# A change to a kernel

A Trainium2 kernel in raw Bass. Each change is traced through the code before it is run; then its result is given, and at the end why.

## The inputs

From the reference program:

~~~python
kernel_name = 'mk_metaformer_d4_conv_nchw256_r4_5ba5d0'
~~~

The reference program's inputs, by name, type and shape:

~~~text
x: float32 [8, 64, 16, 16]
L0_conv_qkv_w: float32 [192, 64, 1, 1]
L0_conv_qkv_b: float32 [192]
L0_conv_dw3_w: float32 [192, 1, 3, 3]
L0_conv_dw3_b: float32 [192]
L0_conv_pw3_w: float32 [192, 24, 1, 1]
L0_conv_pw3_b: float32 [192]
L0_conv_dw5_w: float32 [192, 1, 5, 5]
L0_conv_dw5_b: float32 [192]
L0_conv_pw5_w: float32 [192, 24, 1, 1]
L0_conv_pw5_b: float32 [192]
L0_conv_proj_w: float32 [64, 192, 1, 1]
L0_conv_proj_b: float32 [64]
L0_ffn_gate_w: float32 [64, 8]
L0_ffn_gate_b: float32 [8]
L0_ffn_W1: float32 [8, 64, 128]
L0_ffn_b1: float32 [8, 128]
L0_ffn_W2: float32 [8, 128, 64]
L0_ffn_b2: float32 [8, 64]
L1_conv_w1: float32 [64, 64, 3, 3]
L1_conv_b1: float32 [64]
L1_conv_w2: float32 [72, 64, 3, 3]
L1_conv_b2: float32 [72]
L1_conv_wd: float32 [64, 64, 3, 3]
L1_ffn_attention_mask: float32 [8, 1, 1, 1024]
L1_ffn_wr: float32 [64, 1]
L1_ffn_br: float32 [1]
L1_ffn_w1: float32 [64, 256]
L1_ffn_b1: float32 [256]
L1_ffn_w2: float32 [256, 64]
L1_ffn_b2: float32 [64]
L2_conv_weight: float32 [256, 64]
L2_conv_bias: float32 [256]
L2_ffn_Wr: float32 [64, 8]
L2_ffn_br: float32 [8]
L2_ffn_W1: float32 [8, 64, 64]
L2_ffn_b1: float32 [8, 64]
L2_ffn_g1: float32 [8, 64]
L2_ffn_be1: float32 [8, 64]
L2_ffn_m1: float32 [8, 64]
L2_ffn_v1: float32 [8, 64]
L2_ffn_W2: float32 [8, 64, 64]
L2_ffn_b2: float32 [8, 64]
L2_ffn_g2: float32 [8, 64]
L2_ffn_be2: float32 [8, 64]
L2_ffn_m2: float32 [8, 64]
L2_ffn_v2: float32 [8, 64]
L2_ffn_Wo: float32 [8, 64, 64]
L2_ffn_bo: float32 [8, 64]
L3_conv_w_in: float32 [64, 1, 3, 3]
L3_conv_b_in: float32 [64]
L3_conv_w_red: float32 [16, 64]
L3_conv_b_red: float32 [16]
L3_conv_w_span: float32 [9, 16]
L3_conv_b_span: float32 [9]
L3_conv_w_out: float32 [64, 1, 3, 3]
L3_conv_b_out: float32 [64]
L3_ffn_gate_w: float32 [64, 8]
L3_ffn_gate_b: float32 [8]
L3_ffn_w1: float32 [8, 64, 256]
L3_ffn_b1: float32 [8, 256]
L3_ffn_w2: float32 [8, 256, 64]
L3_ffn_b2: float32 [8, 64]
~~~

## The kernel

This version passes the check below. Parts that the changes do not touch are left out, as marked.

~~~python
from contextlib import ExitStack
import concourse.bass as bass
import numpy as np
from concourse import mybir
ALU = mybir.AluOpType
ACT = mybir.ActivationFunctionType
F32 = mybir.dt.float32
BF16 = mybir.dt.bfloat16
FP16 = mybir.dt.float16
I32 = mybir.dt.int32
AX = mybir.AxisListType
P = 128
B, C, H, W = 8, 64, 16, 16
NB = B // 2
PIX = H * W
COLS = NB * PIX
HC = COLS // 2
TILES = B * PIX // P
PITCH, PW = H + 2, W + 4
PROWS = 2 + NB * PITCH
AROWS = (NB - 1) * PITCH + H
E = 8
HD = 8
SCALES = 3
SAMPLES = 36
CG = 16
FH0, FH1, FH3 = 128, 256, 256
CAP = -(-5 * B * PIX // (4 * E))
TOPK = PIX // 2 - 1
GSCALE = 4096.0
BIG = 1.0e30
# ... lines 32 to 38 stand in the diff
     ("qidx", 2), ("wd", 5 * C)],
    [("wr1", 2), ("br1", 1), ("before1", 2 * PIX), ("w1_1", 2 * FH1), ("b1_1", 2), ("w2_1", 2 * C), ("b2_1", 1)],
    [("ssw", 4 * P), ("ssb", 4)],
    [("wr2", E), ("br2", E), ("w1_2", E * P), ("w2_2", E * P), ("wo_2", E * P), ("bn1", 5 * E),
     ("bn2", 5 * E), ("bo2", P)],
    [("dwi", 9), ("dbi", 1), ("red", 32), ("bred", 1), ("span", 9 * P), ("dwo", 9), ("dbo", 1)],
    [("gate3", 2 * E), ("gb3", E), ("tri", P), ("w1_3", E * FH3), ("b1_3", E * 2), ("w2_3", E * 2 * C), ("b2_3", C)],
]
AT = {}
WIDTH = []
for _n, _s in enumerate(SECTIONS):
    _at = 0
# ... lines 51 to 54 left out
def build(nc, x_dram, packs, out_dram):
    with ExitStack() as ctx:
        def sb(name, shape, dt=F32, where=None):
            return (where or ctx).enter_context(nc.sbuf_tensor(name, shape, dt))
        def sem(name):
            return ctx.enter_context(nc.semaphore(name))
# ... lines 61 to 68 left out
        def bank(n, cols=512):
            return PS[:, n * 512:n * 512 + cols]
        def wt(name, a=0, n=None, p0=0, p1=P):
            s, at, cols = AT[name]
            n = cols - a if n is None else n
            return wsb[s][p0:p1, at + a:at + a + n]
        x_in = sem("x_in")
        w_in = [sem(f"w_in{n}") for n in range(len(SECTIONS))]
        stored = sem("stored")
        ln_centered, ln_squared, ln_var, ln_sd, ln_rstd, ln_spread, ln_placed, ln_done = (sem(n) for n in (
            "ln_centered", "ln_squared", "ln_var", "ln_sd", "ln_rstd", "ln_spread", "ln_placed", "ln_done"))
        dve_step = sem("dve_step")
        act_step = sem("act_step")
        pool_step = sem("pool_step")
# ... lines 83 to 85 left out
        def after(eng, ins):
            steps["dve"] += 1
            ins.then_inc(dve_step, 1)
            eng.wait_ge(dve_step, steps["dve"])
        def after_act(eng, ins):
            steps["act"] += 1
            ins.then_inc(act_step, 1)
            eng.wait_ge(act_step, steps["act"])
        def after_pool(eng, ins):
            steps["pool"] += 1
            ins.then_inc(pool_step, 1)
            eng.wait_ge(pool_step, steps["pool"])
        def ln_pe(pe, n):
            for h in range(2):
                pe.matmul(bank(h), wt("center"), X[:, h * HC:(h + 1) * HC], start=True, stop=True).then_inc(ln_centered, 1)
            for h in range(2):
                pe.wait_ge(ln_squared, 2 * n + h + 1)
                for q in range(4):
                    mm = pe.matmul(bank(2 + h, P)[32 * q:32 * q + 32, :], wt("mean32"), SQ[:, h * HC + q * P:h * HC + (q + 1) * P],
                                   start=True, stop=True, tile_position=(0, 32 * q))
# ... lines 106 to 112 left out
        def ln_act(act, n, eps):
# ... lines 114 to 116 left out
            for h in range(2):
                act.wait_ge(ln_var, 2 * n + h + 1)
                act.activation(SD[:, h * P:(h + 1) * P], bank(2 + h, P), ACT.Sqrt, bias=wt(eps)).then_inc(ln_sd, 1)
        def ln_dve(dve, n, out_of):
# ... lines 121 to 124 left out
            for h in range(2):
                c = slice(h * P, (h + 1) * P)
                dve.wait_ge(ln_sd, 2 * n + h + 1)
                dve.reciprocal(SD[:, c], SD[:, c]).then_inc(ln_rstd, 1)
            for h in range(2):
# ... lines 130 to 132 left out
                dve.tensor_tensor(o, o, view(bank(2 + h)), ALU.mult).then_inc(ln_done, 1)
# ... lines 134 to 137 left out
        def pair(pad, h, dy, dx):
            r0 = 2 * h * PITCH + dy
            if r0 + 2 * PITCH <= PROWS:
                v = pad[:, r0:r0 + 2 * PITCH, dx:dx + W].rearrange("p (b r) w -> p b r w", b=2)
                return v[:, :, 0:H, :]
            v = pad[:, r0 - (PITCH - H):r0 + 2 * PITCH - (PITCH - H), dx:dx + W].rearrange("p (b r) w -> p b r w", b=2)
            return v[:, :, PITCH - H:PITCH, :]
        def acc_images(acc, h):
            r0 = 2 * h * PITCH
            if r0 + 2 * PITCH <= AROWS:
                return acc[:, r0:r0 + 2 * PITCH, :].rearrange("p (b r) w -> p b r w", b=2)[:, :, 0:H, :]
            r0 -= PITCH - H
            return acc[:, r0:r0 + 2 * PITCH, :].rearrange("p (b r) w -> p b r w", b=2)[:, :, PITCH - H:PITCH, :]
        def tok(t):
            bh, r = t // (2 * NB), t % (2 * NB)
            return slice(C * bh, C * bh + C), slice(r * P, (r + 1) * P)
        with ExitStack() as sctx, nc.Block() as block:
            QKVP = [sb(f"QKVP{j}", [P, PROWS, PW], F32, sctx) for j in range(3)]
            D5 = [sb(f"D5_{j}", [P, AROWS, W], F32, sctx) for j in range(3)]
            D3 = [sb(f"D3_{j}", [P, COLS], F32, sctx) for j in range(3)]
# ... lines 158 to 171 stand in the diff
                for g in range(2):
                    sp.dma_start(X[C * g:C * g + C, :].rearrange("c (b p) -> c b p", b=NB), xv[g]).then_inc(x_in, 16)
                for n in range(3):
                    load_weights(sp, n)
            @block.gpsimd
            def _(pool):
                for j in range(3):
                    pool.memset(QKVP[j][:, :, :], 0.0).then_inc(padded, 1)
                pool.memset(KV[:, :, :, :, 256:257], 1.0).then_inc(ones_set, 1)
                pool.wait_ge(w_in[0], 16)
# ... lines 182 to 192 stand in the diff
                pe.wait_ge(w_in[0], 16)
                ln_pe(pe, 0)
                pe.wait_ge(w_in[1], 16)
                qbank = [4, 5, 6, 7, 2, 3]
                for j in range(3):
                    for h in range(2):
                        if j == 0 or (j, h) == (2, 0):
                            pe.wait_ge(ln_done, 2 if j else h + 1)
                        pe.matmul(bank(qbank[2 * j + h]), wt("wq3", j * P, P), Y[:, h * HC:(h + 1) * HC],
                                  start=True, stop=True).then_inc(qkv_ps, 1)
                def kv_group(s, g):
# ... lines 204 to 206 left out
                    for i in range(2):
# ... lines 208 to 212 left out
                        else:
                            for j in range(3):
                                r0 = g * PITCH + i * (H // 2)
                                src = D3[j][:, cc] if s == 1 else D5[j][:, r0:r0 + H // 2, :].rearrange("p r w -> p (r w)")
                                mm = pe.matmul(o, src, wt("pwkv", ((s - 1) * 3 + j) * 2 * P, 2 * P),
                                               start=(j == 0), stop=(j == 2))
                    mm.then_inc(kv_ps, 1)
                def vk(s):
                    pe.wait_ge(kv_ready, 4 * s + 4)
                    if s == 0:
                        pe.wait_ge(ones_set, 1)
                    for bp in range(2):
# ... lines 225 to 249 stand in the diff
                            pe.wait_ge(q_ready, 3 + h)
                        for j in range(3):
                            src = D3[j][:, h * HC:(h + 1) * HC] if s == 1 else acc_images(D5[j], h)
                            mm = pe.matmul(bank(4 + h), wt("pwq", ((s - 1) * 3 + j) * P, P), src,
                                           start=(j == 0), stop=(j == 2))
                        mm.then_inc(q_ps, 1)
                for g in range(4):
                    kv_group(0, g)
                pe.wait_ge(qkv_in, 6)
                pe.wait_ge(diag, 27)
                for j in range(3):
                    for h in range(2):
                        for m in range(9):
                            mm = pe.matmul(bank(qbank[2 * j + h]), DG[:, j * 9 + m, :],
                                           pair(QKVP[j], h, 1 + m // 3, 1 + m % 3), start=(m == 0), stop=(m == 8))
                        mm.then_inc(dw3_ps, 1)
                pe.wait_ge(d3_ready, 6)
                vk(0)
# ... lines 268 to 283 stand in the diff
                                       start=(s == 0), stop=(s == SCALES - 1))
                    mm.then_inc(proj_ps, 1)
            @block.scalar
            def _(act):
                qbank = [4, 5, 6, 7, 2, 3]
                act.wait_ge(w_in[0], 16)
                ln_act(act, 0, "epsc")
                act.wait_ge(w_in[1], 16)
                act.wait_ge(padded, 3)
                for j in range(3):
                    for h in range(2):
                        act.wait_ge(qkv_ps, 2 * j + h + 1)
                        src = bank(qbank[2 * j + h])
                        if j == 0:
# ... lines 298 to 303 stand in the diff
                                       bias=wt("db3", j, 1)).then_inc(d3_ready, 1)
                def queries(s):
                    for h in range(2):
# ... lines 307 to 323 stand in the diff
                ln_dve(dve, 0, flat)
                dve.wait_ge(w_in[1], 16)
                def kv_bias(s):
                    for g in range(NB):
                        n = 4 * s + g
                        dve.wait_ge(kv_ps, n + 1)
                        bias = wt("bkv", s * 2 * P, 2 * P).rearrange("p (o c) -> p o c", o=1).broadcast_to([P, 2, 2 * P])
                        dve.tensor_tensor(KV[:, s, g, :, 0:2 * P], bank(n % 2).rearrange("p (t c) -> p t c", t=2), bias,
                                          ALU.add).then_inc(kv_biased, 1)
                def mask_vk(s):
                    for bp in range(2):
                        n = 2 * s + bp
# ... lines 336 to 375 stand in the diff
                    dve.wait_ge(proj_ps, h + 1)
                    dve.scalar_tensor_tensor(out=X[:, c], in0=bank(h), scalar=wt("bproj"), in1=X[:, c],
                                             op0=ALU.add, op1=ALU.add)
        def softmax_dve(dve, LG, RED, n, exps, k, summed):
            mx = RED[:, 0:n].rearrange("p (t o) -> p t o", o=1)
            after(dve, dve.tensor_reduce(RED[:, 0:n], LG[:, :, :], AX.X, ALU.max))
            dve.tensor_tensor(LG[:, :, :], LG[:, :, :], mx.broadcast_to([P, n, E]), ALU.subtract).then_inc(exps, 1)
            dve.wait_ge(summed, k)
            after(dve, dve.tensor_reduce(RED[:, 0:n], LG[:, :, :], AX.X, ALU.add))
            after(dve, dve.reciprocal(RED[:, 0:n], RED[:, 0:n]))
            after(dve, dve.tensor_tensor(LG[:, :, :], LG[:, :, :], mx.broadcast_to([P, n, E]), ALU.mult))
        def rank_dve(dve, PR, CMP, CMP2, RANK):
# ... lines 388 to 393 left out
            after(dve, dve.tensor_tensor(CMP2[:, :, :, :], CMP2[:, :, :, :], low, ALU.mult))
            after(dve, dve.tensor_tensor(CMP[:, :, :, :], CMP[:, :, :, :], CMP2[:, :, :, :], ALU.add))
            after(dve, dve.tensor_reduce(RANK[:, :, :], CMP[:, :, :, :], AX.X, ALU.add))
        with ExitStack() as sctx, nc.Block() as block:
            LG = sb("LG", [P, TILES, E], F32, sctx)
# ... lines 399 to 409 left out
            g_ps, g_exp, g_sum, cw_ready, cwt_ps, cwt_in, hid_ps, hid_in, bc_ps, hs_ready, hs_used, f0_ps, cast0, cwt3_ps = (
                sem(n) for n in ("g_ps", "g_exp", "g_sum", "cw_ready", "cwt_ps", "cwt_in", "hid_ps", "hid_in",
                                 "bc_ps", "hs_ready", "hs_used", "f0_ps", "cast0", "cwt3_ps"))
            CH = 4
            zeroed = sem("zeroed")
# ... lines 415 to 422 left out
            def _(pe):
                ln_pe(pe, 1)
                pe.wait_ge(w_in[2], 16)
                for r in range(TILES // 2):
                    pe.wait_ge(ln_done, 3 + r // NB)
# ... lines 428 to 471 left out
            def _(act):
# ... lines 473 to 477 left out
                for q in range(4):
                    act.wait_ge(cwt_ps, q + 1)
                    act.activation(CWT[0:E, q * HC:(q + 1) * HC], bank(q)[0:E, :], ACT.Copy).then_inc(cwt_in, 1)
                for q in range(2):
                    act.wait_ge(cwt3_ps, q + 1)
                    act.activation(CWT3[0:3 * E, q * 1024:(q + 1) * 1024], bank(4 + q).bitcast(BF16)[0:3 * E, :], ACT.Copy).then_inc(cwt_in, 1)
                for n in range(E * CH):
# ... lines 485 to 487 left out
                    act.activation(HID[:, n % 2, :], bank(2 + n % 3), ACT.Gelu, bias=wt("b1_0", n // CH, 1)).then_inc(hid_in, 1)
            @block.vector
            def _(dve):
# ... lines 491 to 496 left out
                for bh in range(2):
                    gb = wt("gb0").rearrange("p (o e) -> p o e", o=1).broadcast_to([P, 8, E])
                    raw = bank(4, TILES * E).rearrange("p (r h e) -> p h r e", h=2, e=E)
                    ins = dve.tensor_tensor(LG[:, 8 * bh:8 * bh + 8, :], raw[:, bh], gb, ALU.add)
# ... lines 501 to 504 left out
                dve.tensor_tensor(LG[:, :, :], LG[:, :, :], RANK[:, :, :], ALU.mult).then_inc(cw_ready, 1)
# ... lines 506 to 511 left out
                for n in range(E * CH):
# ... lines 513 to 516 left out
                    dve.tensor_tensor(HS[:, n % 4, :], bank(5 + n % 3), HID[:, n % 2, :], ALU.mult).then_inc(hs_ready, 1)
# ... lines 518 to 521 left out
        with ExitStack() as sctx, nc.Block() as block:
# ... lines 523 to 527 left out
            GX = sb("GX", [P, 2, 2, NB, 4, P], FP16, sctx)
# ... lines 529 to 532 left out
            WC = sb("WC", [P, SAMPLES, TILES, 4], F32, sctx)
# ... lines 534 to 537 left out
            BC = sb("BC", [P, 2, 2048], FP16, sctx)
            OH = sb("OH", [P, 2, 2, 2048], FP16, sctx)
            U = [a[:, :].rearrange("p (t k c) -> p t k c", t=TILES, k=4) for a in (SQ, SD)]
            V1 = sb("V1", [P, TILES, 2, CG], F32, sctx)
            VAL = sb("VAL", [P, 2, TILES, 8, CG], F32, sctx)
            (y_pad, c1_ps, h_in, h_pad, c2_ps, gx_ps, gx_hi, gx_done, idx_ready, cast1, idxt_ps, idxt_in, bcx_ps, bcx_in,
             oh_ready, oh_used, ga_ps, u_ready, u_used, val_ready, vt_ps, vt_in, dc_ps, xs_ready) = (
                sem("s3_" + n) for n in ("y_pad", "c1_ps", "h_in", "h_pad", "c2_ps", "gx_ps", "gx_hi", "gx_done", "idx_ready",
# ... lines 546 to 566 left out
            def _(pe):
# ... lines 568 to 576 left out
                for n in range(2 * NB):
                    bl, qh = n // 2, n % 2
                    if n >= 4:
                        pe.wait_ge(gx_done, n - 3)
                    for k in range(4):
                        r0 = bl * PITCH + 2 + qh * (H // 2) + k // 2
                        src = XS[k % 2][:, r0:r0 + H // 2, :].rearrange("p r w -> p (r w)")
# ... lines 584 to 586 left out
                pe.wait_ge(gx_done, 2 * NB)
                for g in range(NB):
                    for i in range(2):
                        for m in range(9):
                            r0 = g * PITCH + i * (H // 2) + 1 + m // 3
                            src = HS3[m % 3][:, r0:r0 + H // 2, :].rearrange("p r w -> p (r w)")
# ... lines 593 to 610 left out
                def gather(s):
                    g = s // 9
                    pe.wait_ge(oh_ready, s + 1)
                    for half in range(2):
                        if s >= 2:
                            pe.wait_ge(u_ready, s - 1)
                        for i in range(8):
                            t = 8 * half + i
                            o = bank(4 + 2 * (s % 2) + half)[:, i * 64:(i + 1) * 64]
                            for qh in range(2):
                                for part in range(2):
                                    src = GX[:, part, qh, i // 2, :, half * C + g * CG:half * C + (g + 1) * CG]
# ... lines 623 to 625 left out
                def contract(ch):
# ... lines 627 to 629 left out
                    for q in range(4):
# ... lines 631 to 633 left out
                        for i in range(4):
                            src = VAL[:, ch % 2, 4 * q + i, 0:ns, :].rearrange("p s c -> p (s c)")
# ... lines 636 to 656 left out
            def _(act):
# ... lines 658 to 660 left out
                for h in range(2):
                    act.wait_ge(c1_ps, h + 1)
                    for k in range(3):
                        a, b = max(0, 1 - k), min(W, W + 1 - k)
                        act.activation(pair(HS3[k], h, 2, 0)[:, :, :, a:b], images(bank(4 + h))[:, :, :, a + k - 1:b + k - 1],
                                       ACT.Identity, bias=wt("c1b")).then_inc(h_in, 1)
                for n in range(2 * NB):
                    bl, qh = n // 2, n % 2
                    act.wait_ge(gx_ps, n + 1)
                    act.activation(GX[:, 0, qh, bl, :, :], bank(n % 4).rearrange("p (k c) -> p k c", k=4), ACT.Copy,
                                   scale=GSCALE).then_inc(gx_hi, 1)
                for q in range(2):
                    act.wait_ge(idxt_ps, q + 1)
                    act.activation(IDXT[:, q * 1024:(q + 1) * 1024], bank(6 + q).bitcast(FP16)[0:SAMPLES, :], ACT.Copy).then_inc(idxt_in, 1)
                def spread(s):
                    for q in range(2):
# ... lines 677 to 680 left out
                        act.activation(BC[:, s % 2, q * 1024:(q + 1) * 1024], PS[:, 1024:2048], ACT.Copy).then_inc(bcx_in, 1)
                def evac(ch):
                    rows = P if ch < 4 else 64
                    for q in range(4):
                        act.wait_ge(vt_ps, 4 * ch + q + 1)
                        act.activation(VTA[0:rows, ch, q * 512:(q + 1) * 512], bank(1)[0:rows, :], ACT.Copy).then_inc(vt_in, 1)
# ... lines 687 to 694 left out
            def _(dve):
# ... lines 696 to 699 left out
                for k in range(2):
                    dve.tensor_copy(XS[k][:, :, :], YP[:, :, 2 + k:2 + k + W]).then_inc(xs_ready, 1)
# ... lines 702 to 704 left out
                for n in range(2 * NB):
                    bl, qh = n // 2, n % 2
# ... lines 707 to 710 left out
                bias = wt("c2b").rearrange("p (o q k) -> p o q k", o=1, q=1).broadcast_to([P, 2, 2, 72])
                for g in range(NB):
                    dve.wait_ge(c2_ps, g + 1)
                    o = PY[:, :, :].rearrange("p (h r) k -> p h r k", h=2)[:, :, 2 * g:2 * g + 2, :]
                    ins = dve.tensor_tensor(o, bank(g, 288).rearrange("p (r h k) -> p h r k", r=2, h=2), bias, ALU.add)
# ... lines 716 to 733 left out
                for k in range(4):
                    wy = (U0, U1)[k // 2][:, :, 0:36].rearrange("p t s -> p s t")
                    wx = (U0, U1)[k % 2][:, :, 36:72].rearrange("p t s -> p s t")
                    ins = dve.scalar_tensor_tensor(out=WC[:, :, :, k], in0=wy, scalar=1.0 / GSCALE, in1=wx, op0=ALU.mult, op1=ALU.mult)
                after(dve, ins)
                def compare(s):
# ... lines 740 to 742 left out
                    for qh in range(2):
                        ins = dve.tensor_scalar(OH[:, s % 2, qh, :], BC[:, s % 2, :], wt("qidx", qh, 1), None, ALU.is_equal)
                    ins.then_inc(oh_ready, 1)
                def weigh(s):
# ... lines 747 to 749 left out
                    for half in range(2):
                        o = U[s % 2][:, 8 * half:8 * half + 8, :, :].rearrange("p t k c -> p (t k) c")
                        src = bank(4 + 2 * (s % 2) + half).rearrange("p (k c) -> p k c", c=CG)
                        w = WC[:, s, 8 * half:8 * half + 8, :].rearrange("p t (k o) -> p (t k) o", o=1).broadcast_to([P, 32, CG])
                        ins = dve.tensor_tensor(o, src, w, ALU.mult)
                    ins.then_inc(u_ready, 1)
# ... lines 756 to 764 left out
        with ExitStack() as sctx, nc.Block() as block:
            WCOL = sb("WCOL", [P, TILES], F32, sctx)
            WSEL = sb("WSEL", [P, TILES], F32, sctx)
            CNT = sb("CNT", [P, 2, TILES], F32, sctx)
            JUNK = sb("JUNK", [P, 2, TILES, PIX], F32, sctx)
            DIAG = sb("DIAG", [P, TILES, P], F32, sctx)
# ... lines 771 to 773 left out
            w_ps, dg_ready, row_ps, dg2_ready, wm_ps, wm_in, hid_ps, hid_in, hid_used, f_ps = (sem("s4_" + n) for n in (
# ... lines 775 to 780 left out
            def _(pe):
                ln_pe(pe, 3)
                pe.wait_ge(w_in[4], 16)
                for r in range(TILES // 2):
                    pe.wait_ge(ln_done, 7 + r // NB)
                    mm = pe.matmul(bank(4)[:, r * 2:(r + 1) * 2], Y[:, r * P:(r + 1) * P], wt("wr1"), start=True, stop=True)
                mm.then_inc(w_ps, 1)
                for q in range(4):
                    pe.wait_ge(dg_ready, q + 1)
                    pe.matmul(bank(q), wt("ones"), DIAG[:, 4 * q:4 * q + 4, :], start=True, stop=True).then_inc(row_ps, 1)
# ... lines 791 to 815 left out
            def _(act):
                ln_act(act, 3, "epst")
                act.wait_ge(w_in[4], 16)
                for bp in range(2):
                    act.wait_ge(wm_ps, bp + 1)
                    act.activation(WMB[:, bp * HC:(bp + 1) * HC], bank(6 + bp), ACT.Copy).then_inc(wm_in, 1)
                for n, (bh, bp, m) in enumerate(UNITS):
# ... lines 823 to 825 left out
                    act.activation(HID[:, n % 4, :], bank(2 + n % 2), ACT.Gelu_apprx_tanh, bias=wt("b1_1", m, 1)).then_inc(hid_in, 1)
            @block.vector
            def _(dve):
# ... lines 829 to 831 left out
                for bh in range(2):
                    raw = bank(4, TILES).rearrange("p (r h) -> p h r", h=2)
                    ins = dve.tensor_scalar(WCOL[:, 8 * bh:8 * bh + 8], raw[:, bh], wt("br1"), None, ALU.add)
                after(dve, ins)
                for t in range(TILES):
                    ins = dve.tensor_scalar(DIAG[:, t, :], wt("ident"), WCOL[:, t:t + 1], None, ALU.mult)
                    if t % 4 == 3:
                        ins.then_inc(dg_ready, 1)
                for t in range(TILES):
# ... lines 841 to 843 left out
                    ins = dve.scalar_tensor_tensor(out=JUNK[:, 1, t, :], in0=row, scalar=WCOL[:, t:t + 1],
# ... lines 845 to 850 left out
                for t in range(TILES):
                    ins = dve.tensor_scalar(DIAG2[:, t, :], wt("ident"), WSEL[:, t:t + 1], None, ALU.mult)
                ins.then_inc(dg2_ready, 1)
# ... lines 854 to 861 left out
        with ExitStack() as sctx, nc.Block() as block:
            GATES = [sb(f"GATE{k}", [P, COLS], F32, sctx) for k in range(4)]
            ST = sb("ST", [P, COLS], F32, sctx)
            gate_ps, gate_in = sem("s5_gate_ps"), sem("s5_gate_in")
# ... lines 866 to 880 left out
            def _(act):
                ln_act(act, 4, "epsc")
                act.wait_ge(w_in[5], 16)
                for k in range(4):
                    for h in range(2):
                        act.wait_ge(gate_ps, 2 * k + h + 1)
                        act.activation(GATES[k][:, h * HC:(h + 1) * HC], bank(gbank[2 * k + h]), ACT.Sigmoid,
                                       bias=wt("ssb", k, 1)).then_inc(gate_in, 1)
# ... lines 889 to 902 left out
        with ExitStack() as sctx, nc.Block() as block:
            SUM = sb("SUM", [P, PIX], F32, sctx)
            LG = sb("LG2", [P, 2, E], F32, sctx)
# ... lines 906 to 909 left out
            BNS = [sb(f"BNS{i}", [P, E], F32, sctx) for i in range(2)]
            BNT = [sb(f"BNT{i}", [P, E], F32, sctx) for i in range(2)]
# ... lines 912 to 914 left out
            (bn_sd, bn_done, sum_done, g_ps, g_exp, g_sum, g_ready, wt_ps, wt_in, wb_ps, wb_in, a_ps, a_in, b_ps, b_in, weighted,
             c_done, f_ps) = (sem("s6_" + n) for n in (
# ... lines 917 to 965 left out
            def _(act):
                ln_act(act, 5, "epst")
                act.wait_ge(w_in[6], 16)
                for i in range(2):
                    act.activation(BNS[i][:, :], wt(f"bn{i + 1}", 4 * E, E), ACT.Sqrt, bias=wt("epsb")).then_inc(bn_sd, 1)
# ... lines 971 to 973 left out
                act.activation(WT[:, :], bank(5)[0:E, 0:PIX], ACT.Copy).then_inc(wt_in, 1)
                for q in range(4):
                    act.wait_ge(wb_ps, q + 1)
                    act.activation(WB[:, 2 * q:2 * q + 2, :], bank(4 + q).rearrange("p (e n) -> p e n", e=2), ACT.Copy).then_inc(wb_in, 1)
                act.wait_ge(bn_done, 1)
                def relu1(n):
# ... lines 980 to 982 left out
                    act.activation(H1[:, n % 2, :], bank(2 + n % 2), ACT.Relu, bias=BNT[0][:, n // 2:n // 2 + 1],
                                   scale=BNS[0][:, n // 2:n // 2 + 1]).then_inc(a_in, 1)
                def relu2(n):
# ... lines 986 to 988 left out
                    act.activation(H2[:, n % 2, :], bank(4 + n % 2), ACT.Relu, bias=BNT[1][:, n // 2:n // 2 + 1],
                                   scale=BNS[1][:, n // 2:n // 2 + 1]).then_inc(b_in, 1)
# ... lines 991 to 996 left out
            def _(dve):
                ln_dve(dve, 5, flat)
                dve.wait_ge(ln_done, 12)
                dve.tensor_reduce(SUM[:, :], Y[:, :].rearrange("p (b n) -> p n b", b=NB), AX.X, ALU.add).then_inc(sum_done, 1)
# ... lines 1001 to 1003 left out
                for i in range(2):
# ... lines 1005 to 1009 left out
                    ins = dve.tensor_tensor(BNT[i][:, :], BNT[i][:, :], wt(name, 2 * E, E), ALU.add)
                ins.then_inc(bn_done, 1)
# ... lines 1012 to 1018 left out
                for n in range(NU):
# ... lines 1020 to 1023 left out
                    dve.tensor_tensor(H2W[:, n % 2, :].rearrange("p (b n) -> p b n", b=2),
                                      H2[:, n % 2, :].rearrange("p (b n) -> p b n", b=2), w, ALU.mult).then_inc(weighted, 1)
# ... lines 1026 to 1029 left out
        with ExitStack() as sctx, nc.Block() as block:
# ... lines 1031 to 1035 left out
            y_pad, pads, diag, ones_set, z_ps, z_in, r_ps, r_in, k_ps, k_used, o_ready, o_ps = (sem("s7_" + n) for n in (
# ... lines 1037 to 1043 left out
            def _(pool):
# ... lines 1045 to 1048 left out
                for i, name in enumerate(("dwi", "dwo")):
                    for m in range(9):
                        pool.tensor_scalar(DGI[:, 9 * i + m, :], wt("ident"), wt(name, m, 1), None, ALU.mult).then_inc(diag, 1)
# ... lines 1052 to 1078 left out
            def _(act):
# ... lines 1080 to 1082 left out
                for h in range(2):
                    act.wait_ge(z_ps, h + 1)
                    act.activation(pair(ZP, h, 2, 2), images(bank(4 + h)), ACT.Identity, bias=wt("dbi")).then_inc(z_in, 1)
                for h in range(2):
                    act.wait_ge(r_ps, h + 1)
                    act.activation(R[0:32, h * HC:(h + 1) * HC], bank(6 + h)[0:32, :], ACT.Relu, bias=wt("bred", 0, 1, 0, 32)).then_inc(r_in, 1)
            @block.vector
            def _(dve):
# ... lines 1091 to 1096 left out
                for n in range(18):
# ... lines 1098 to 1101 left out
                    dve.tensor_tensor(images(o), images(bank(n % 4)), pair(ZP, h, 1 + k // 3, 1 + k % 3), ALU.mult).then_inc(k_used, 1)
# ... lines 1103 to 1111 left out
        with ExitStack() as sctx, nc.Block() as block:
            LG = sb("LG8", [P, TILES, E], F32, sctx)
# ... lines 1114 to 1118 left out
            TOT = sb("TOT", [P, 3, TILES, E], F32, sctx)
            GATE = sb("GATE8", [P, 2, TILES], F32, sctx)
            DIAG = sb("DIAG8", [P, TILES, P], F32, sctx)
# ... lines 1122 to 1127 left out
            (g_ps, g_exp, g_sum, oh_ready, cum_ps, nm_ready, t_ps, t_in, yu_in, scale_ready, sc_ps, sc_in, hid_ps, hid_in_a, hid_in_v,
             hid_used, f_ps) = (sem("s8_" + n) for n in (
# ... lines 1130 to 1133 left out
            zeroed = sem("s8_zeroed")
# ... lines 1135 to 1139 left out
            def _(pe):
                ln_pe(pe, 7)
                pe.wait_ge(w_in[8], 16)
                for r in range(TILES // 2):
                    pe.wait_ge(ln_done, 15 + r // NB)
# ... lines 1145 to 1149 left out
                pe.matmul(bank(7, P), wt("ones"), oh, start=True, stop=True).then_inc(cum_ps, 1)
# ... lines 1151 to 1190 left out
            def _(act):
# ... lines 1192 to 1195 left out
                for bh in range(2):
                    act.activation(YU[0:C, bh * COLS:(bh + 1) * COLS], Y[C * bh:C * bh + C, :], ACT.Copy).then_inc(yu_in, 1)
                act.wait_ge(g_exp, 1)
                act.activation(LG[:, :, :], LG[:, :, :], ACT.Exp).then_inc(g_sum, 1)
                for k in range(2):
                    for q in range(4):
                        act.wait_ge(t_ps, 4 * k + q + 1)
                        o = OHT[0:E, q * HC:(q + 1) * HC] if k == 0 else YU[C:C + E, q * HC:(q + 1) * HC]
                        act.activation(o, bank(q)[0:E, :], ACT.Copy).then_inc(t_in, 1)
                for n in range(0, NU, 2):
# ... lines 1206 to 1209 left out
                    act.activation(HID[:, n % 4, :], bank(2 + n % 4), ACT.Relu, bias=wt("b1_3", 2 * e + m, 1)).then_inc(hid_in_a, 1)
                for bp in range(2):
                    act.wait_ge(sc_ps, bp + 1)
                    act.activation(SCB[:, bp * HC:(bp + 1) * HC], bank(6 + bp), ACT.Copy).then_inc(sc_in, 1)
            @block.vector
            def _(dve):
# ... lines 1216 to 1218 left out
                for bh in range(2):
                    gb = wt("gb3").rearrange("p (o e) -> p o e", o=1).broadcast_to([P, 8, E])
                    raw = bank(4, TILES * E).rearrange("p (r h e) -> p h r e", h=2, e=E)
                    ins = dve.tensor_tensor(LG[:, 8 * bh:8 * bh + 8, :], raw[:, bh], gb, ALU.add)
# ... lines 1223 to 1232 left out
                for i, d in enumerate((1, 2, 4, 8)):
                    src, dst = TOT[:, i % 2], TOT[:, (i + 1) % 2]
# ... lines 1235 to 1238 left out
                after(dve, dve.tensor_tensor(TOT[:, 1, :, :], TOT[:, 1, :, :], OH8[:, :, :], ALU.mult))
                after(dve, dve.tensor_reduce(GATE[:, 1, :], TOT[:, 1, :, :], AX.X, ALU.add))
                after(dve, dve.tensor_scalar(GATE[:, 1, :], GATE[:, 1, :], float(CAP), None, ALU.is_le))
                after(dve, dve.tensor_tensor(GATE[:, 0, :], GATE[:, 0, :], GATE[:, 1, :], ALU.mult))
                for t in range(TILES):
                    ins = dve.tensor_scalar(DIAG[:, t, :], wt("ident"), GATE[:, 0, t:t + 1], None, ALU.mult)
                ins.then_inc(scale_ready, 1)
# ... lines 1246 to 1253 left out
                for bp in range(2):
# ... lines 1255 to 1258 left out
                    after(dve, dve.tensor_tensor(FIN[:, 0, :], bank(bp), SCB[:, c], ALU.mult))
# ... lines 1260 to 1266 left out
        with nc.Block() as block:
            @block.sync
            def _(sp):
                ov = out_dram.rearrange("(g b) c p -> g c b p", g=2)
                for g in range(2):
                    sp.dma_start(ov[g], X[C * g:C * g + C, :].rearrange("c (b p) -> c b p", b=NB)).then_inc(stored, 16)
                sp.wait_ge(stored, 32)
def pack_weights(v):
    packs = [np.zeros((P, w), np.float32) for w in WIDTH]
    def put(name, a, p0=0, at=0):
        a = np.asarray(a)
        a = a.reshape(a.shape[0], -1)
        s, c0, cols = AT[name]
        assert at + a.shape[1] <= cols, name
        packs[s][p0:p0 + a.shape[0], c0 + at:c0 + at + a.shape[1]] = a
    def twice(name, a, at=0):
        a = np.asarray(a)
        put(name, a.reshape(a.shape[0], -1), 0, at)
        put(name, a.reshape(a.shape[0], -1), 64, at)
    def diag2(name, a, at=0, width=None):
        width = width or a.shape[1]
        put(name, a, 0, at)
        put(name, a, 64 if a.shape[0] == 64 else a.shape[0], at + width)
    def rows(name, a, at=0):
        put(name, np.broadcast_to(np.asarray(a).reshape(1, -1), (P, np.asarray(a).size)), 0, at)
    f = np.float32
    eye = np.eye(P, dtype=f)
    blocks = np.kron(np.eye(2, dtype=f), np.ones((C, C), f))
    put("ident", eye)
    put("center", eye - blocks / C)
    put("mean32", np.kron(np.eye(2, dtype=f), np.full((C, 16), 1.0 / C, f)))
    for q in range(4):
        for bh in range(2):
            put("spread", np.ones((1, C), f), 32 * q + 16 * bh, q * P + C * bh)
    put("epsc", np.full((P, 1), 1e-6, f))
    put("epst", np.full((P, 1), 1e-5, f))
    put("epsa", np.full((P, 1), 1e-15, f))
    put("epsb", np.full((P, 1), 1e-3, f))
    ch = [np.array([g * 24 + j * HD + e for g in range(8) for e in range(HD)]) for j in range(3)]
    qkv_w = v["L0_conv_qkv_w"][:, :, 0, 0]
    for j in range(3):
        diag2("wq3", qkv_w[ch[j]].T, j * P)
# ... lines 1309 to 1313 left out
    for i in range(2):
        diag2("wkv", qkv_w[ch[1 + i]].T, i * P)
    for s, (w, b) in enumerate((("qkv_w", "qkv_b"), ("pw3_w", "pw3_b"), ("pw5_w", "pw5_b"))):
        b = v["L0_conv_" + b]
        rows("bkv", np.concatenate([b[ch[1]], b[ch[1]], b[ch[2]], b[ch[2]]]), s * 2 * P)
        twice("bqq", b[ch[0]][:, None], s)
        if s == 0:
            continue
        pw = v["L0_conv_" + w][:, :, 0, 0]
        for j in range(3):
            m = np.zeros((3, C, C), f)
            for o in range(3):
                for g in range(8):
                    m[o, g * HD:(g + 1) * HD, g * HD:(g + 1) * HD] = pw[g * 24 + o * HD:g * 24 + (o + 1) * HD,
                                                                        j * HD:(j + 1) * HD].T
            diag2("pwq", m[0], ((s - 1) * 3 + j) * P)
            for i in range(2):
                diag2("pwkv", m[1 + i], (2 * ((s - 1) * 3 + j) + i) * P)
# ... lines 1332 to 1337 stand in the diff
    rows("before", np.tril(np.ones((E, E), f), -1))
    for e in range(E):
        diag2("w1_0", v["L0_ffn_W1"][e], e * 2 * FH0)
    put("b1_0", v["L0_ffn_b1"].T)
    for e in range(E):
        put("w2_0", v["L0_ffn_W2"][e], 0, e * C)
    put("b2_0", v["L0_ffn_b2"])
    put("sel24", np.tile(np.eye(E, dtype=f), (3, 1)))
    c1, c2 = v["L1_conv_w1"], v["L1_conv_w2"]
    order = np.array([(s * 2 + xy) for xy in range(2) for s in range(SAMPLES)])
    for m in range(9):
        diag2("c1w", c1[:, :, m // 3, m % 3].T, m * P)
        diag2("c2w", c2[order][:, :, m // 3, m % 3].T, m * 144)
    twice("c1b", v["L1_conv_b1"][:, None])
    rows("c2b", v["L1_conv_b2"][order])
    pix = np.arange(P)
    tap = np.arange(SAMPLES) % 9
    for h in range(2):
        py = (pix // W + h * H // 2)[:, None] + (tap // 3 - 1)[None]
        px = (pix % W)[:, None] + (tap % 3 - 1)[None]
        put("pos", np.concatenate([py, px], 1).astype(f), 0, h * 72)
        put("qidx", (pix + h * P)[:, None].astype(f), 0, h)
    wd = v["L1_conv_wd"].reshape(C, 4, CG, 9).transpose(1, 3, 2, 0).reshape(SAMPLES * CG, C)
    for n in range(5):
        put("wd", wd[n * P:(n + 1) * P], 0, n * C)
    diag2("wr1", v["L1_ffn_wr"])
    rows("br1", v["L1_ffn_br"])
    for h in range(2):
        put("before1", (np.arange(PIX)[None] < (pix + h * P)[:, None]).astype(f), 0, h * PIX)
    diag2("w1_1", v["L1_ffn_w1"])
    put("b1_1", v["L1_ffn_b1"].reshape(2, P).T)
    for m in range(2):
        put("w2_1", v["L1_ffn_w2"][m * P:(m + 1) * P], 0, m * C)
    twice("b2_1", v["L1_ffn_b2"][:, None])
    put("ones", np.ones((P, P), f))
    for k in range(4):
        diag2("ssw", v["L2_conv_weight"][k * C:(k + 1) * C].T, k * P)
# ... lines 1375 to 1381 left out
    for n in (1, 2):
        for i, name in enumerate(("b", "g", "be", "m", "v")):
            twice(f"bn{n}", v[f"L2_ffn_{name}{n}"].T, i * E)
    put("bo2", np.concatenate([v["L2_ffn_bo"], v["L2_ffn_bo"]], 1))
    twice("dwi", v["L3_conv_w_in"].reshape(C, 9))
    twice("dbi", v["L3_conv_b_in"][:, None])
    diag2("red", v["L3_conv_w_red"].T, 0)
    put("bred", v["L3_conv_b_red"][:, None], 0)
    put("bred", v["L3_conv_b_red"][:, None], 16)
    for k in range(9):
        a = np.broadcast_to(v["L3_conv_w_span"][k][:, None], (16, C))
        put("span", a, 0, k * P)
        put("span", a, 16, k * P + C)
        put("span", np.broadcast_to(v["L3_conv_b_span"][k:k + 1, None], (1, P)), 32, k * P)
# ... lines 1396 to 1399 left out
    put("tri", np.triu(np.ones((P, P), f)))
    put("w1_3", v["L3_ffn_w1"].transpose(1, 0, 2))
    for e in range(E):
        put("w1_3", np.full((1, FH3), -BIG, f), C + e, e * FH3)
        for m in range(2):
            put("b1_3", v["L3_ffn_b1"][e, m * P:(m + 1) * P, None], 0, 2 * e + m)
            put("w2_3", v["L3_ffn_w2"][e, m * P:(m + 1) * P], 0, (2 * e + m) * C)
    put("b2_3", v["L3_ffn_b2"])
    return packs
def kernel(**inputs):
    import concourse.bacc as bacc
    from concourse.bass_utils import run_bass_kernel_spmd
    v = {k: np.asarray(a) for k, a in inputs.items()}
    nc = bacc.Bacc("TRN2", target_bir_lowering=False, num_devices=1)
    arrays = {"x_dram": np.ascontiguousarray(v["x"]).reshape(B, C, PIX)}
    x_dram = nc.dram_tensor("x_dram", (B, C, PIX), F32, kind="ExternalInput").ap()
# ... lines 1416 to 1419 left out
    out = nc.dram_tensor("out_dram", (B, C, PIX), F32, kind="ExternalOutput").ap()
    build(nc, x_dram, packs, out)
    r = run_bass_kernel_spmd(nc, [arrays], core_ids=[0])
    return r.results[0]["out_dram"].reshape(B, C, H, W)
~~~

## The check

Each version is built for the chip and then run in the instruction-level simulator with its race detector on. The run must end, and the outputs must be finite and agree with the reference within bounds. A version can fail by a data race, a semaphore race, a deadlock, NaN or inf, wrong values, a read of memory that it has not written, or a refusal by the build. The simulator fills memory that was never written with NaN and refuses most reads of bytes that still belong to an earlier tile.

## Change 1, to the kernel above

~~~diff
--- before.py
+++ after.py
@@ -32,7 +32,7 @@
 SECTIONS = [
     [("center", P), ("mean32", 32), ("spread", 4 * P), ("ident", P), ("ones", P), ("before", E * E), ("epsc", 1), ("epst", 1), ("epsa", 1), ("epsb", 1)],
     [("wq3", 3 * P), ("bq3", 3), ("wkv", 2 * P), ("bkv", SCALES * 2 * P), ("dw5", 75), ("db5", 3), ("dw3", 27), ("db3", 3),
-     ("pwq", 6 * P), ("bqq", 3), ("pwkv", 12 * P), ("proj", 3 * P), ("bproj", 1), ("vkmask", P)],
+     ("pwq", 6 * P), ("bqq", 3), ("pwkv", 12 * P), ("proj", 3 * P), ("bproj", 1), ("vkmask", P), ("headmask", 32), ("headspread", 4 * P)],
     [("gate0", 2 * E), ("gb0", E), ("w1_0", E * 2 * FH0), ("b1_0", E), ("w2_0", E * C), ("b2_0", C),
      ("sel24", E)],
     [("c1w", 9 * P), ("c1b", 1), ("c2w", 9 * 144), ("c2b", 72), ("pos", 2 * 72),
@@ -158,14 +158,20 @@
             QR = [sb(f"QR{s}", [P, COLS], F32, sctx) for s in range(SCALES)]
             ATT = [sb(f"ATT{s}", [P, COLS], F32, sctx) for s in range(SCALES)]
             KV = sb("KV", [P, SCALES, NB, 2, 257], F32, sctx)
-            VKD = sb("VKD", [P, SCALES, NB, 2, P], F32, sctx)
+            VK = sb("VK", [P, SCALES, NB, P], F32, sctx)
+            KSUM = sb("KSUM", [P, SCALES, NB, 32], F32, sctx)
             DG = sb("DG", [P, 27, P], F32, sctx)
-            RD = sb("RD", [P, HC], F32, sctx)
+            RD = sb("RD", [P, PIX], F32, sctx)
+            TAP = [sb(f"TAP{i}", [P, AROWS, W], F32, sctx) for i in range(2)]
+            D5B = sb("D5B", [P, AROWS, W], F32, sctx)
             padded, diag, ones_set, qkv_in, kv_ps, kv_biased, kv_ready, dw3_ps, d3_ready, d5_ready = (sem(n) for n in (
                 "padded", "diag", "ones_set", "qkv_in", "kv_ps", "kv_biased", "kv_ready", "dw3_ps", "d3_ready", "d5_ready"))
-            qkv_ps, q_ps, q_ready, vk_ps, vk_ready, nd_ps, den_out, att_ready, proj_ps = (sem(n) for n in (
-                "qkv_ps", "q_ps", "q_ready", "vk_ps", "vk_ready", "nd_ps", "den_out", "att_ready", "proj_ps"))
-            NDG = SCALES * 2
+            qkv_ps, q_ps, q_ready, vk_ps, vk_ready, den_ps, den_out, den_inv, num_ps, num_out, inv_ps, att_ready, proj_ps = (
+                sem(n) for n in ("qkv_ps", "q_ps", "q_ready", "vk_ps", "vk_ready", "den_ps", "den_out", "den_inv", "num_ps",
+                                 "num_out", "inv_ps", "att_ready", "proj_ps"))
+            tap_ready, tap_used, d5a_ready = sem("tap_ready"), sem("tap_used"), sem("d5a_ready")
+            VTAPS = 14
+            GTAPS = 25 - VTAPS
             @block.sync
             def _(sp):
                 xv = x_dram.rearrange("(g b) c p -> g c b p", g=2)
@@ -182,11 +188,22 @@
                 pool.wait_ge(w_in[1], 16)
                 for m in range(27):
                     pool.tensor_scalar(DG[:, m, :], wt("ident"), wt("dw3", m, 1), None, ALU.mult).then_inc(diag, 1)
-                for s in range(SCALES):
+                def keys(s):
                     for g in range(NB):
                         pool.wait_ge(kv_biased, 4 * s + g + 1)
                         k = KV[:, s, g, :, 0:P]
                         pool.tensor_scalar(k, k, 0.0, None, ALU.max).then_inc(kv_ready, 1)
+                keys(0)
+                for j in range(3):
+                    for i in range(1, GTAPS):
+                        n = j * (GTAPS - 1) + i
+                        pool.wait_ge(tap_ready, j * GTAPS + i + 1)
+                        pool.tensor_tensor(D5B[:, :, :], D5B[:, :, :], TAP[n % 2][:, :, :], ALU.add).then_inc(tap_used, 1)
+                        pool.wait_ge(tap_used, n)
+                    pool.wait_ge(d5a_ready, j + 1)
+                    pool.tensor_tensor(D5[j][:, :, :], D5[j][:, :, :], D5B[:, :, :], ALU.add).then_inc(d5_ready, 1)
+                keys(1)
+                keys(2)
             @block.tensor
             def _(pe):
                 pe.wait_ge(x_in, 32)
@@ -225,25 +242,39 @@
                         n = 2 * s + bp
                         if n >= 2:
                             pe.wait_ge(vk_ready, n - 1)
+                            if bp == 1:
+                                pe.wait_ge(den_out, s)
                         for i in range(2):
                             for half in range(2):
                                 kv = KV[:, s, 2 * bp + i, half, :]
                                 mm = pe.matmul(bank(6 + n % 2)[:, i * 129:(i + 1) * 129], kv[:, 0:P], kv[:, P:257],
                                                start=(half == 0), stop=(half == 1))
                         mm.then_inc(vk_ps, 1)
-                def num_den(s):
+                def den(s):
+                    pe.wait_ge(vk_ready, 2 * s + 2)
+                    pe.wait_ge(q_ready, 2 * s + 2)
+                    for bl in range(NB):
+                        mm = pe.matmul(bank(7, PIX)[32 * bl:32 * bl + 32, :], KSUM[:, s, bl, :], QR[s][:, bl * PIX:(bl + 1) * PIX],
+                                       start=True, stop=True, tile_position=(0, 32 * bl))
+                    mm.then_inc(den_ps, 1)
+                def attend(s):
                     for bp in range(2):
                         n = 2 * s + bp
-                        pe.wait_ge(vk_ready, n + 1)
-                        pe.wait_ge(q_ready, 2 * s + bp + 1)
+                        if n >= 1:
+                            pe.wait_ge(num_out, n)
+                        for i in range(2):
+                            bl = 2 * bp + i
+                            mm = pe.matmul(bank(2)[:, i * PIX:(i + 1) * PIX], VK[:, s, bl, :],
+                                           QR[s][:, bl * PIX:(bl + 1) * PIX], start=True, stop=True)
+                        mm.then_inc(num_ps, 1)
+                        pe.wait_ge(den_inv, s + 1)
                         if n >= 1:
                             pe.wait_ge(att_ready, n)
-                        for d in range(2):
-                            for i in range(2):
-                                bl = 2 * bp + i
-                                mm = pe.matmul(bank(2 + d)[:, i * PIX:(i + 1) * PIX], VKD[:, s, bl, d, :],
-                                               QR[s][:, bl * PIX:(bl + 1) * PIX], start=True, stop=True)
-                        mm.then_inc(nd_ps, 1)
+                        for i in range(2):
+                            bl = 2 * bp + i
+                            mm = pe.matmul(bank(3)[:, i * PIX:(i + 1) * PIX], wt("headspread", bl * P, P), RD[:, :],
+                                           start=True, stop=True)
+                        mm.then_inc(inv_ps, 1)
                 def queries(s):
                     for h in range(2):
                         if s == 2:
@@ -268,16 +299,19 @@
                 queries(1)
                 for g in range(4):
                     kv_group(1, g)
-                num_den(0)
-                vk(1)
-                num_den(1)
+                den(0)
                 pe.wait_ge(d5_ready, 3)
                 queries(2)
                 for g in range(4):
                     kv_group(2, g)
+                attend(0)
+                vk(1)
+                den(1)
                 vk(2)
-                num_den(2)
-                pe.wait_ge(att_ready, NDG)
+                attend(1)
+                den(2)
+                attend(2)
+                pe.wait_ge(att_ready, 2 * SCALES)
                 for h in range(2):
                     for s in range(SCALES):
                         mm = pe.matmul(bank(h), wt("proj", s * P, P), ATT[s][:, h * HC:(h + 1) * HC],
@@ -298,6 +332,19 @@
                             act.activation(QR[0][:, h * HC:(h + 1) * HC], src, ACT.Relu, bias=wt("bqq", 0, 1)).then_inc(q_ready, 1)
                         act.activation(pair(QKVP[j], h, 2, 2), images(src), ACT.Identity, bias=wt("bq3", j, 1)).then_inc(qkv_in, 1)
                 for j in range(3):
+                    for i in range(GTAPS):
+                        m = VTAPS + i
+                        src = QKVP[j][:, m // 5:m // 5 + AROWS, m % 5:m % 5 + W]
+                        if i == 0:
+                            if j:
+                                act.wait_ge(d5_ready, j)
+                            act.activation(D5B[:, :, :], src, ACT.Identity, bias=wt("db5", j, 1), scale=wt("dw5", j * 25 + m, 1)).then_inc(tap_ready, 1)
+                            continue
+                        n = j * (GTAPS - 1) + i
+                        if n > 2:
+                            act.wait_ge(tap_used, n - 2)
+                        act.activation(TAP[n % 2][:, :, :], src, ACT.Copy, scale=wt("dw5", j * 25 + m, 1)).then_inc(tap_ready, 1)
+                for j in range(3):
                     for h in range(2):
                         act.wait_ge(dw3_ps, 2 * j + h + 1)
                         act.activation(D3[j][:, h * HC:(h + 1) * HC], bank(qbank[2 * j + h]), ACT.Identity,
@@ -307,17 +354,23 @@
                         act.wait_ge(q_ps, 2 * (s - 1) + h + 1)
                         act.activation(QR[s][:, h * HC:(h + 1) * HC], bank(4 + h), ACT.Relu, bias=wt("bqq", s, 1)).then_inc(q_ready, 1)
                 def den(s):
+                    act.wait_ge(den_ps, s + 1)
+                    if s >= 1:
+                        act.wait_ge(inv_ps, 2 * s)
+                    act.activation(RD[:, :], bank(7, PIX), ACT.Identity, bias=wt("epsa")).then_inc(den_out, 1)
+                def numerators(s):
                     for bp in range(2):
                         n = 2 * s + bp
-                        act.wait_ge(nd_ps, n + 1)
-                        if n >= 1:
-                            act.wait_ge(att_ready, n)
-                        act.activation(RD[:, :], bank(3), ACT.Identity, bias=wt("epsa")).then_inc(den_out, 1)
+                        act.wait_ge(num_ps, n + 1)
+                        act.activation(ATT[s][:, bp * HC:(bp + 1) * HC], bank(2), ACT.Copy).then_inc(num_out, 1)
                 queries(1)
                 den(0)
+                queries(2)
+                numerators(0)
                 den(1)
-                queries(2)
+                numerators(1)
                 den(2)
+                numerators(2)
             @block.vector
             def _(dve):
                 dve.wait_ge(w_in[0], 16)
@@ -336,40 +389,46 @@
                         dve.wait_ge(vk_ps, n + 1)
                         for i in range(2):
                             ps = bank(6 + n % 2)[:, i * 129:(i + 1) * 129]
-                            dve.tensor_tensor(VKD[:, s, 2 * bp + i, 0, :], ps[:, 0:P], wt("vkmask"), ALU.mult)
-                            ins = dve.tensor_scalar(VKD[:, s, 2 * bp + i, 1, :], wt("vkmask"), ps[:, P:P + 1], None, ALU.mult)
+                            dve.tensor_tensor(VK[:, s, 2 * bp + i, :], ps[:, 0:P], wt("vkmask"), ALU.mult)
+                            ins = dve.tensor_scalar(KSUM[:, s, 2 * bp + i, :], wt("headmask"), ps[:, P:P + 1], None, ALU.mult)
                         ins.then_inc(vk_ready, 1)
+                def invert(s):
+                    dve.wait_ge(den_out, s + 1)
+                    dve.reciprocal(RD[:, :], RD[:, :]).then_inc(den_inv, 1)
                 def divide(s):
                     for bp in range(2):
                         n = 2 * s + bp
-                        dve.wait_ge(den_out, n + 1)
-                        after(dve, dve.reciprocal(RD[:, :], RD[:, :]))
-                        dve.tensor_tensor(ATT[s][:, bp * HC:(bp + 1) * HC], bank(2), RD[:, :], ALU.mult).then_inc(att_ready, 1)
+                        a = ATT[s][:, bp * HC:(bp + 1) * HC]
+                        dve.wait_ge(num_out, n + 1)
+                        dve.wait_ge(inv_ps, n + 1)
+                        dve.tensor_tensor(a, a, bank(3), ALU.mult).then_inc(att_ready, 1)
                 def depthwise5(j):
-                    for m in range(25):
+                    for m in range(VTAPS):
                         src = QKVP[j][:, m // 5:m // 5 + AROWS, m % 5:m % 5 + W]
                         w = wt("dw5", j * 25 + m, 1)
                         if m == 0:
-                            after(dve, dve.tensor_scalar(D5[j][:, :, :], src, w, wt("db5", j, 1), ALU.mult, ALU.add))
+                            after(dve, dve.tensor_scalar(D5[j][:, :, :], src, w, None, ALU.mult))
                         else:
                             ins = dve.scalar_tensor_tensor(out=D5[j][:, :, :], in0=src, scalar=w, in1=D5[j][:, :, :],
                                                            op0=ALU.mult, op1=ALU.add)
-                            if m < 24:
+                            if m < VTAPS - 1:
                                 after(dve, ins)
                             else:
-                                ins.then_inc(d5_ready, 1)
+                                ins.then_inc(d5a_ready, 1)
                 kv_bias(0)
                 dve.wait_ge(qkv_in, 6)
-                depthwise5(0)
-                depthwise5(1)
+                for j in range(3):
+                    depthwise5(j)
                 mask_vk(0)
                 kv_bias(1)
+                invert(0)
+                kv_bias(2)
                 divide(0)
                 mask_vk(1)
+                invert(1)
+                mask_vk(2)
                 divide(1)
-                depthwise5(2)
-                kv_bias(2)
-                mask_vk(2)
+                invert(2)
                 divide(2)
                 for h in range(2):
                     c = slice(h * HC, (h + 1) * HC)
@@ -1332,6 +1391,10 @@
     for s in range(SCALES):
         diag2("proj", v["L0_conv_proj_w"][:, s * C:(s + 1) * C, 0, 0].T, s * P)
     twice("bproj", v["L0_conv_proj_b"][:, None])
+    heads = np.kron(np.eye(2 * E, dtype=f), np.ones((HD, 1), f))
+    put("headmask", np.concatenate([heads, heads], 1))
+    for bl in range(NB):
+        put("headspread", heads.T, 32 * bl, bl * P)
     put("vkmask", np.kron(np.eye(16, dtype=f), np.ones((HD, HD), f)))
     diag2("gate0", v["L0_ffn_gate_w"])
     rows("gb0", v["L0_ffn_gate_b"])
~~~

### Trace

1. Hunks in order.
- Section table: `headmask` (32 columns) and `headspread` (4·128) join section 1.
- Buffers: `VKD` becomes `VK` and `KSUM`; `RD` becomes [128, 256]; `TAP0`, `TAP1`, `D5B` are new. New semaphores are `den_ps`, `den_inv`, `num_ps`, `num_out`, `inv_ps`, `tap_ready`, `tap_used`, `d5a_ready`; `nd_ps` goes.
- Pool: `keys(s)` is split, and tap sums in `D5B` are added into `D5[j]`.
- PE: `den` into bank 7, `attend` into banks 2 and 3, an extra `den_out` wait in `vk`, and a new order.
- ACT: 33 tap activations read `QKVP`; `den` and `numerators` are reworked.
- DVE: `mask_vk`, `invert`, `divide`, 14 taps instead of 25, and a new order.
- `pack_weights`: the two new tables.

2. Tables. `heads` is `kron(eye(16), ones((8,1)))`, shape [128, 16]; doubled it is [128, 32], equal to the declared width. `heads.T` [16, 128] goes to rows 32·bl, columns bl·128, ending at 512. `KSUM[ch, m]` keeps ksum[ch] where m % 16 is the head of ch, so den row 32·bl+m is that head's denominator. The spread picks rows 32·bl to 32·bl+15 and weighs the rest by 0. The duplicate rows are also den+1e-15, so their reciprocals are finite and 0 times them is 0. The values close.

3. Space. `VKD` frees 12288 bytes per partition. `VK` takes 6144, `KSUM` 1536, `TAP` 2·4480, `D5B` 4480; `RD` shrinks by 1024 and section 1 grows by 2176. Net growth is about 10 KB. The stage's own buffers come to 128704 bytes. The layout of the `wsb` buffers is left out, so no total is formed.

4. Tap counters, Pool against ACT. GTAPS = 11. For j=0, i=1: n=1, Pool waits `tap_ready` 2, the `D5B` write and `TAP[1]`. Middle, j=1, i=1: n=11, Pool waits `tap_ready` 13, and `tap_used` reaches 11. Last, j=2, i=10: n=30, `tap_ready` 33. ACT before `TAP[n%2]` waits `tap_used` n-2, the previous reader of that slot: n=3 waits 1, n=30 waits 28. Pool's `pool.wait_ge(tap_used, n)` orders each in-place sum with the next. These close.

5. Does ACT overwrite `D5B` too early? For j=1 it waits `d5_ready` 1, which follows Pool's final read of `D5B`. Pool's final add waits `d5a_ready` j+1, and all 14 DVE taps are chained with `after`. The bias moves from DVE to the i=0 activation, so it is added once. Taps 0..13 and 14..24 cover 25. Bounds for m=24: rows 4..73 of 74, columns 4..19 of 20. Closed.

6. Who wrote `QKVP` before ACT's tap reads? ACT itself: `act.activation(pair(QKVP[j], h, 2, 2), images(src), ACT.Identity, ...).then_inc(qkv_in, 1)`, six times, with `qkv_in` reaching 6. The diff's next lines start `for j in range(3): for i in range(GTAPS):`. With j=0 and i=0, the only condition is `if j: act.wait_ge(d5_ready, j)`, which is skipped. The activation reads `QKVP[0][:, 2:72, 4:20]`, overlapping the images just written. Context lines 298 to 303 are printed in full, and no `act.wait_ge(qkv_in, ...)` stands among them.

7. Is that pair ordered by another path? The ACT waits between the `QKVP[0]` writes and the read are `qkv_ps` 3..6. PE raises them from `wq3` matmuls that wait on `ln_done`, never on `qkv_in`. So no path leads from completion of the two `QKVP[0]` writes to the read. n=1 and n=2 have no wait either. n=3 waits `tap_used` 1, which depends on `tap_ready` 2, later ACT completions; j=1 and j=2 are ordered through `d5_ready`, whose DVE part waited `qkv_in` 6. The exposed reads are the first three, of `QKVP[0]`.

8. Does ACT's queue order suffice? ScalarE is a strict FIFO, but that is issue order. The Trainium skill's VectorE page reports that a same-engine read-after-write without a semaphore can read stale, a ScalarE accumulator used by the next op included. It also says one intervening op removed the staleness on VectorE; here four `QKVP` writes intervene, so the value on silicon may well be right. A detector of unordered accesses does not judge by distance, and the kernel itself guards such pairs: `after`, and `dve.wait_ge(ln_done, 12)` before DVE reads its own `Y`. The pair is unordered by any semaphore: finding.

9. PE banks. `den(0)` writes bank 7 after `vk_ready` 2, so DVE's read of n=1 is over. `vk(1)` n=3 rewrites bank 7 after `den_out` 1; `vk(2)` n=5 after `den_out` 2. `attend` bank 2 waits `num_out` n and bank 3 waits `att_ready` n. For n=0, the bank's last readers ended with `d3_ready` 6. `den` outputs use 32 rows at 32·bl with column tile 32·bl, one quadrant each, so the clears stay separate. Closed.

10. `RD`. ACT `den(1)` waits `inv_ps` 2, PE's last read; that in turn followed `den_inv` 1. DVE waits `den_out`, and PE waits `den_inv`. In the last round `den(2)` waits `inv_ps` 4. Closed.

11. Deadlock. PE `vk(2)` n=5 needs `den_out` 2; ACT `den(1)` needs `den_ps` 2 and `inv_ps` 2, both issued earlier by PE. ACT `numerators(0)` needs `num_ps` 1 and 2; the second needs `num_out` 1, given by its first trip. DVE: `mask_vk(2)` needs `vk_ps` 6, and PE reaches it before `attend(1)`, which needs `att_ready` 2 from `divide(0)`. PE's `d5_ready` 3 needs Pool, ACT taps and DVE taps, none of which needs later PE work. `keys(1)` needs `kv_biased` 8, which DVE gives after `mask_vk(0)`. No cycle.

12. Operands. Pool works in SBUF only. DVE `divide` reads one PSUM input, bank 3. ACT's `scale` is a [128, 1] operand, which the activation takes. Closed.

13. Weighing. Synchronisation between engines, values and order all close. The one open pair is ACT's write of `QKVP[0]` and its own tap read with no wait on `qkv_in`, and it is met on every schedule at the first tap. The forecast is a race report there; the remaining doubt is whether the detector treats ACT's in-order stream as ordered.

Verdict before the run: it fails with a data race (chance of passing: 35 in 100).

### Result

The version failed with a data race.

~~~text
RaceCondition: Single-core race (core 0)
READ(QKVP0) without proper synchronization with prior op WRITE(QKVP0) which is Activation instruction #6, but this READ is only synchronized with Activation instructions through #4.
Prior Instruction I-500 : ACT Activation out=[dt.float32@QKVP0_set+42:[[1480, 128], [360, 2], [20, 16], [1, 16]]] in=[dt.float32@PS_set+2048:[[4096, 128], [1, 512]], dt.float32@wbuf1_set+384:[[4883, 128], [1, 1]], 1, 0] func=ActivationFunctionType.Identity  update:S[qkv_in]++1
Current Instruction I-512 : ACT Activation out=[dt.float32@D5B_set:[[1120, 128], [1, 1120]]] in=[dt.float32@QKVP0_set+44:[[1480, 128], [20, 70], [1, 16]], dt.float32@wbuf1_set+1486:[[4883, 128], [1, 1]], dt.float32@wbuf1_set+1425:[[4883, 128], [1, 1]], 0] func=ActivationFunctionType.Identity  update:S[tap_ready]++1
~~~

## Trying a fix

Steps 6 and 7 found it. I-500 is the h=0 image write into `QKVP[0]` at offset 42 (2·20+2); I-512 is tap m=14, reading from 44 (2·20+4) into `D5B`. Its coverage ends at Activation #4, short of write #6. The repair must order both `QKVP[0]` writes before the taps that read them.

~~~diff
--- before.py
+++ after.py
@@ -332,4 +332,5 @@
                             act.activation(QR[0][:, h * HC:(h + 1) * HC], src, ACT.Relu, bias=wt("bqq", 0, 1)).then_inc(q_ready, 1)
                         act.activation(pair(QKVP[j], h, 2, 2), images(src), ACT.Identity, bias=wt("bq3", j, 1)).then_inc(qkv_in, 1)
+                act.wait_ge(qkv_in, 6)
                 for j in range(3):
                     for i in range(GTAPS):
~~~

The six `pair` writes each raise `qkv_in` and precede the wait in ACT's stream, so count 6 is reached without later work and covers all three `QKVP` buffers for every tap. No buffer or count changes. The remaining risk is a fault hidden behind the first: the `TAP` and `D5B` hand-offs, the reordered attention stage, or values with `ACT.Copy` and a per-partition scale. The waits recount cleanly, so a pass is likely. Chance of passing: 88 in 100.

The patched version passed the check.

The run confirms that `act.wait_ge(qkv_in, 6)` removes the race and that the check finds no second fault behind it; the patched version was not run on a chip. The patch cures the fault with a little more order than needed: the `QKVP[0]` taps also wait for the other four image writes. The `QKVP[1]` and `QKVP[2]` taps gain no new order, because their waits on `d5_ready` already put them after all six. Overlap with those writes is given up; no part of the change is, and the printed code shows no other place to mend.

## Why change 1 failed

The rule that decides the case, that a read of what the same engine wrote needs proper synchronization (here a wait or an explicit drain), comes from the message; the Trainium skill's VectorE page agrees. Before the change ACT only wrote `QKVP`, and its readers, PE and DVE, each waited for all six writes. On a chip, harm is unsettled: staleness is unlikely with four activations after the nearest `QKVP[0]` write, but ScalarE was not measured that way.

The trace in hindsight. Steps 6 and 7 decided it, and they hold. The result settles the doubt left in steps 8 and 13: the detector does not treat ACT's issue order as order. Step 3 formed no total because a layout is left out; the patched version was built and passed, so the space sufficed. The pass also bears out the counters, bank waits, `RD` waits and values that steps 2, 4, 5 and 9 to 12 closed. Step 7's claim that three reads are exposed is confirmed only for the first, since the run stopped there and the patch orders all three.

To carry over. When work that reads a buffer is moved onto the engine that wrote it, check that some semaphore wait on this engine, or an explicit drain, puts the write's completion before the read, for instance a wait on the write's own semaphore or on one raised after another engine has waited for it, as `d5_ready` is here. Waits held by the buffer's readers on other engines do not cover it unless this engine in turn waits on something that follows them.
